# A change to a kernel

A Trainium2 kernel in raw Bass. Each change is traced through the code before it is run; then its result is given, and at the end why.

## The inputs

The reference program's inputs, by name, type and shape:

~~~text
L0_attn_X: float32 [32, 256, 128]
L0_attn_Wq: float32 [128, 1024]
L0_attn_bq: float32 [1024]
L0_attn_Wk: float32 [128, 1024]
L0_attn_Wv: float32 [128, 1024]
L0_attn_Wproj: float32 [1024, 128]
L0_attn_bproj: float32 [128]
L0_attn_Wr: float32 [128, 160]
L0_attn_br: float32 [160]
L0_attn_b_nd: float32 [10, 128]
L0_ffn_router_w: float32 [8, 128]
L0_ffn_w1: float32 [8, 512, 128]
L0_ffn_b1: float32 [8, 512]
L0_ffn_w2: float32 [8, 128, 512]
L0_ffn_b2: float32 [8, 128]
~~~

## The kernel

This version passes the check below. Parts that the changes do not touch are left out, as marked.

~~~python
from contextlib import ExitStack
import concourse.bass as bass
from concourse import mybir
ALU = mybir.AluOpType
ACT = mybir.ActivationFunctionType
AX_X = mybir.AxisListType.X
F32 = mybir.dt.float32
F32R = mybir.dt.float32r
U32 = mybir.dt.uint32
I32 = mybir.dt.int32
P = 128
BANK = 512
NEG = -1.0e9
BIG = 3.0e38
EPS = 1e-5
def at(start, size):
    return slice(start, start + size) if isinstance(start, int) else bass.ds(start, size)
def here(i, h, heads, start):
    return heads if h >= 0 else not isinstance(i, int) or i > start
def wait_from(engine, semaphore, value):
    if not isinstance(value, int) or value > 0:
        engine.wait_ge(semaphore, value)
def wait_apart(engine, semaphore, value, met):
    if isinstance(value, int):
        wait_from(engine, semaphore, value)
    else:
        value = engine.to_reg(value)
        engine.wait_ge(met, 1)
        engine.wait_ge(semaphore, value)
def build(nc, X, Wq, bq, Wk, Wv, Wproj, bproj, Wr, br, b_nd, router_w, w1, b1, w2, b2, out):
    B, T, E = X.shape
    NB, WIN = b_nd.shape
    H = Wr.shape[1] // NB
    DQ = Wq.shape[1] // H
    NX, FF, _ = w1.shape
    TILES = B * T // P
    PAIRS = H // 2
    QUADS = H // 4
    FC = FF // P
    BLOCKS = B * T // BANK
    PER = BANK // P
    TOP = 2
    PLACES = (TOP * B * T - NX) // BANK + NX
    HALF = B // 2
    GROUPS = H // PER
    RS = 3 * PER * NB
    RP = 2 * PER * NB
    SCALE = 1.0 / float(DQ) ** 0.5
    PB = 8
    LB = 4
    ROWS_AHEAD = 4
    assert E == P and WIN == P and T == 2 * P and 2 * DQ == P and FC == 4 and NX == 8 and H == 16
    ctx = ExitStack()
    with ctx:
        top = [((nc.sbuf_base + 31) // 32) * 32]
        def sb(name, shape, dt=F32):
            size = 4
            for n in shape[1:]:
                size *= n
            t = nc.alloc_sbuf_tensor_at(name, shape, dt, offset=top[0])
            top[0] += (size + 31) // 32 * 32
            return t
        def sem(name):
            return ctx.enter_context(nc.semaphore(name))
# ... lines 65 to 73 left out
        wv_lo = sb("wv_lo", [P, H * DQ], F32R)
        wproj = sb("wproj", [P, PAIRS, E])
        ident = sb("ident", [P, P])
        brev = sb("brev", [NB, WIN])
        place = sb("place", [P, TILES, TOP], U32)
        wtop = sb("wtop", [P, TILES, TOP])
        owner = sb("owner", [1, PLACES + 1], U32)
        shared = top[0]
        ROW1, ROW2 = 2 * FF + FC, FF + E
        w1s = sb("w1s", [P, NX, ROW1], F32R)
# ... lines 84 to 87 left out
        zero = sb("zero", [P, BANK])
        small_at = top[0]
        lg2 = sb("lg2", [P, TILES, NX])
        one2 = sb("one2", [P, TILES, NX])
# ... lines 92 to 115 left out
        rwT = sb("rwT", [P, NX])
        assert top[0] <= nc.sbuf_usable_end, (top[0], nc.sbuf_usable_end)
        prep_end = top[0]
        top[0] = small_at
        wqk_r = sb("wqk_r", [P, 2, H * DQ])
        top[0] = shared
        bq_bc = sb("bq_bc", [P, H * DQ])
        xn = sb("xn", [P, 2, PER, P])
        wr_r = sb("wr_r", [P, H * NB])
        stats = sb("stats", [P, TILES, 6])
        mean = sb("mean", [P, TILES])
        var = sb("var", [P, TILES])
        std = sb("std", [P, TILES])
        rstd = sb("rstd", [P, TILES])
        lgT = sb("lgT", [NX, BANK])
        rw_r = sb("rw_r", [NX, E])
        b_r = sb("b_r", [NB, WIN])
        brev_hi = sb("brev_hi", [NB, WIN], F32R)
        brev_lo = sb("brev_lo", [NB, WIN], F32R)
        bT = sb("bT", [P, NB])
        b1_r = sb("b1_r", [NX * FC, P])
        br_bc = sb("br_bc", [P, H * NB])
        flip = sb("flip", [P, P])
        assert top[0] <= shared + NX * ROW1 * 4, (top[0] - shared, NX * ROW1 * 4)
        top[0] = shared
        extra = sb("extra", [P, H, 2 * P])
        val = sb("val", [P, 2, H * DQ])
        rT0 = sb("rT0", [RS, GROUPS // 2, 2, T], F32R)
        probT = sb("probT", [P, 4, 3 * P])
        w2b = sb("w2b", [P, 2, ROW2])
        placed = sb("placed", [P, ROWS_AHEAD, PER, E])
        qk = sb("qk", [P, 2, 2, T])
        prob = sb("prob", [P, PB, 2 * P])
        low = sb("low", [P, LB, 2])
        total = sb("total", [P, PB, 2])
        inv = sb("inv", [P, PB, 2])
        at_now = sb("at_now", [P, PER, TOP], U32)
        between = top[0]
        gst = sb("gst", [P, 2, BANK])
        logit = sb("logit", [P, LB, 2 * P])
        r_raw = sb("r_raw", [RP, BANK])
        r_hi = sb("r_hi", [RP, BANK], F32R)
        r_lo = sb("r_lo", [RP, BANK], F32R)
        xrow = sb("xrow", [P, PER, E])
        headT = sb("headT", [P, 2, T])
        rT1 = sb("rT1", [RS, GROUPS // 2, 2, T], F32R)
        yget = sb("yget", [P, 2, PER, TOP, E])
        rT = (rT0, rT1)
        attention_end = top[0]
        top[0] = between
        xb_hi = sb("xb_hi", [P, 2, BANK], F32R)
        xb_lo = sb("xb_lo", [P, 2, BANK], F32R)
        hid = sb("hid", [P, 2, FC, BANK])
        yrow = sb("yrow", [P, 2, PER, E])
        assert top[0] <= attention_end
        top[0] = max(attention_end, prep_end)
        xq = sb("xq", [P, T])
        xq_hi = sb("xq_hi", [P, 2, T], F32R)
        xq_lo = sb("xq_lo", [P, 2, T], F32R)
        fill = sb("fill", [P, P])
        upto = sb("upto", [P, P])
        keep = sb("keep", [P, 3 * P])
        w1b = sb("w1b", [P, 2, ROW1], F32R)
        assert top[0] <= nc.sbuf_usable_end, top[0]
        ps = ctx.enter_context(nc.psum_tensor("ps", [P, 8, BANK], F32))
        ROW = 2 * P
        skew = nc.dram_tensor("skew", [2 * H * P * ROW], F32)
        xn_d = nc.dram_tensor("xn_d", [B * T, E], F32)
        x_place = nc.dram_tensor("x_place", [PLACES * BANK, E], F32)
        y_place = nc.dram_tensor("y_place", [PLACES * BANK, E], F32)
        w1_d = nc.dram_tensor("w1_d", [NX, P, ROW1], F32)
        w2_d = nc.dram_tensor("w2_d", [NX, P, ROW2], F32)
        def skew_rows(tile, head, count, first, size, pitch):
            return bass.AP(skew, (tile * H + head) * P * ROW + first,
                           [[pitch, P], [P * ROW, count], [1, size]])
        x_in = [sem(f"x_in{q}") for q in range(4)]
# ... lines 192 to 226 left out
        zeroed = sem("zeroed")
# ... lines 228 to 252 left out
        logit0_made = sem("logit0_made")
        g_made = [sem(f"g_made{t}") for t in range(2)]
        mean_psum = sem("mean_psum")
        centred = sem("centred")
# ... lines 257 to 261 left out
        r_copied = sem("r_copied")
        r_high = sem("r_high")
        r_low = sem("r_low")
        r_in = [sem(f"r_in{n}") for n in range(2)]
        skew_out = [sem(f"skew_out{n}") for n in range(2)]
        skew_in = [sem(f"skew_in{u}") for u in range(2 * GROUPS)]
        logit_made = sem("logit_made")
        prob_made = sem("prob_made")
# ... lines 270 to 278 left out
        PREP = [("w2", NX, False), ("small", 3, False), ("brev", 1, False), ("w1", NX, True)]
        FIRST, SPLITS_BEFORE = {}, []
# ... lines 281 to 287 left out
        PREP_GROUPS, PREP_SPLITS = n, s
        RING = 4
        XT_BANK, LGT_BANK, LG_BANK = (4, 5), 6, 7
        H_BANK, Y_BANK, XB_BANK = (0, 1, 2, 3), (4, 5), (7, 6)
        S_BANK, PT_BANK, KEY_BANK, HEAD_BANK, MISC_BANK = ((0, 1), (2, 3)), 4, 5, 6, 7
        QK_MEAN_BANK, WV_MEAN_BANK, WR_MEAN_BANK = (4, 5, 6, 7), (4, 5), 6
        UNITS = [(0, 0, "v", 0, 0, 0), (0, 1, "g", 2, 1, 0), (0, 2, "r", 0, 0, 1), (0, 3, "g", 3, 0, 0),
# ... lines 295 to 297 left out
        UNITS_FINAL = [unit for unit in UNITS if not unit[5]]
        START = [(kind, k, t) for _, _, kind, k, t, ahead in UNITS if ahead]
        POSITIONS_OWN = [(g, t) for _, _, kind, g, t, ahead in UNITS if kind == "g" and not ahead]
        POSITIONS_AHEAD = [(g, t) for _, _, kind, g, t, ahead in UNITS if kind == "g" and ahead]
        LAG = 2
        MOVES = (1, 1, 1, 2, 2, 2, 3, 3)
        MOVES_FINAL = (0, 0, 1, 1, 1, 1, 2, 2)
        def units_at(slot, place, more):
            table = UNITS if more else UNITS_FINAL
            return [(n, kind, k, t, ahead) for n, (at_slot, at_place, kind, k, t, ahead) in enumerate(table)
                    if at_slot == slot and at_place == place]
        def unit_taken(engine, kind, k, t, seq):
            if kind == "v":
                engine.wait_ge(val_made, 4 * seq + (2 * k + t + 1))
            elif kind == "r":
                engine.wait_ge(r_copied, seq + 1)
            else:
                engine.wait_ge(g_made[t], 4 * seq + (k + 1))
        block = ctx.enter_context(nc.Block())
        @block.sync
        def _(sp):
# ... lines 319 to 345 left out
            def keep_rows(k, u):
                wait_apart(sp, xn_made, k + 1, w2_in)
                sp.dma_start(xn_v[:, at(PER * k, PER), :], xn[:, u, :, :]).then_inc(xn_out[u], 16)
            zero_v = x_place[:, :].rearrange("(n p r) e -> n p (r e)", p=P, r=PER)
            def zero_places(n):
                sp.dma_start(zero_v[at(n, 1), :, :].rearrange("n p c -> p (n c)"), zero[:, :]).then_inc(zeroed, 16)
# ... lines 352 to 355 left out
            keep_rows(0, 0)
            keep_rows(1, 1)
            sp.wait_ge(brev_split, 2)
            sp.wait_ge(basis_zero, 1)
            for part, src in enumerate((brev_hi, brev_lo, brev_hi)):
                for n in range(PER):
                    row = (part * PER + n) * NB
                    sp.dma_start(basis[row:row + NB, n * P:(n + 1) * P].bitcast(F32),
                                 src[:, :].bitcast(F32)).then_inc(basis_in, 16)
            with sp.Fori(1, BLOCKS // 2) as kk:
                for u in range(2):
                    keep_rows(2 * kk + u, u)
                for n in range(per):
                    zero_places(kk * per + (PLACES - per * (BLOCKS // 2) + n))
            sp.wait_ge(prep_high, PREP_GROUPS)
            sp.wait_ge(prep_low, PREP_SPLITS)
            sp.wait_ge(b_put, 1)
            sp.dma_start(w1_d[:, :, :].rearrange("e p c -> p e c"), w1s[:, :, :].bitcast(F32)).then_inc(w_stored, 16)
            def write_unit(i, g, t):
                sp.wait_ge(g_made[t], 4 * i + (g + 1))
                wait_from(sp, skew_in[2 * g + t], i * 16)
                src = gst[:, t, :].rearrange("p (h j) -> p h j", h=PER)
                sp.dma_start(skew_rows(t, PER * g, PER, 0, P, ROW), src).then_inc(skew_out[t], 16)
                if t == 1:
                    sp.dma_start(skew_rows(t, PER * g, PER, P, P, ROW), src).then_inc(skew_out[t], 16)
            def read_unit(i, g, t):
                sp.wait_ge(skew_out[t], (i * GROUPS + g + 1) * 16 * (t + 1))
                wait_from(sp, logit_made, i * PAIRS + 2 * (g + 1) - PAIRS)
                dst, src = extra[:, PER * g:PER * g + PER, t * P:(t + 1) * P], skew_rows(t, PER * g, PER, P - 1, P, ROW - 1)
                sp.dma_start(dst, src).then_inc(skew_in[2 * g + t], 16)
            def positions(i, units):
                for n, (g, t) in enumerate(units):
                    write_unit(i, g, t)
                    if n > 0:
                        read_unit(i, *units[n - 1])
                read_unit(i, *units[-1])
            def spread_weights(seq):
                par = seq % 2
                sp.wait_ge(r_low, seq + 1)
                for t in range(2):
                    wait_from(sp, g_made[t], 4 * (seq - 1))
                for s, part in enumerate((r_hi, r_hi, r_lo)):
                    for a in range(2):
                        sp.dma_start(rT[par][s * PER * NB:(s + 1) * PER * NB, :, a, :].bitcast(F32),
                                     part[a * PER * NB:(a + 1) * PER * NB, :].bitcast(F32).rearrange("p (k q) -> p k q", q=T)
                                     ).then_inc(r_in[par], 16)
            def fetch_rows(i):
                wait_from(sp, spread, i * (PER * TOP * 16))
                sp.dma_start(xrow[:, :, :], xn_v[:, PER * i:PER * i + PER, :]).then_inc(xrow_in, 16)
            def sequence(i, more=True):
                write_unit(i, *POSITIONS_OWN[0])
                write_unit(i, *POSITIONS_OWN[1])
                read_unit(i, *POSITIONS_OWN[0])
                if more:
                    spread_weights(i + 1)
                read_unit(i, *POSITIONS_OWN[1])
                positions(i, POSITIONS_OWN[2:])
                if i >= HALF + 2:
                    store(i - HALF - 2)
                if more:
                    positions(i + 1, POSITIONS_AHEAD[:2])
                    if i == HALF - 1:
                        first_rows()
                    positions(i + 1, POSITIONS_AHEAD[2:])
                    if i + 1 < HALF:
                        fetch_rows(i + 1)
            out_v = out.rearrange("b (u p) e -> p (b u) e", p=P)
            def store(n):
                sp.wait_ge(added, 2 * TOP * (n + 1))
                sp.wait_ge(attn_added, QUADS * (2 * n + 2))
                sp.dma_start(out_v[:, PER * n:PER * n + PER, :], acc[:, PER * n:PER * n + PER, :]).then_inc(out_done, 16)
# ... lines 427 to 433 left out
            def first_weights(b, u, k):
                wait_apart(sp, hid_made, (b - 1) * FC, filled)
                e = sp.value_load(owner[0:1, at(b, 1)], min_val=0, max_val=NX - 1)
                sp.dma_start(w1b[:, u, :].bitcast(F32), w1_d[bass.ds(e, 1), :, :].rearrange("a p c -> p (a c)")
                             ).then_inc(w1b_in[u], 16)
            def second_weights(b, u, k):
                wait_apart(sp, y_made, b - 1, filled)
                e = sp.value_load(owner[0:1, at(b, 1)], min_val=0, max_val=NX - 1)
                sp.dma_start(w2b[:, u, :], w2_d[bass.ds(e, 1), :, :].rearrange("a p c -> p (a c)")
                             ).then_inc(w2b_in[u], 16)
            xp_v = x_place[:, :].rearrange("(u p) e -> p u e", p=P)
            yp_v = y_place[:, :].rearrange("(u p) e -> p u e", p=P)
            def block_rows(b, v):
                wait_apart(sp, xb_psum, b - (ROWS_AHEAD - 1), filled)
                sp.dma_start(placed[:, v, :, :], xp_v[:, at(PER * b, PER), :]).then_inc(rows_in[v], 16)
            def block_out(b, u, k):
                wait_apart(sp, y_made, b + 1, filled)
                sp.dma_start(yp_v[:, at(PER * b, PER), :], yrow[:, u, :, :]).then_inc(y_out[u], 16)
            def experts(b, u, v):
                if not isinstance(b, int) or b + 1 < PLACES:
                    first_weights(b + 1, 1 - u, None)
                if not isinstance(b, int) or b + 3 < PLACES:
                    block_rows(b + 3, (v + 3) % ROWS_AHEAD)
                if not isinstance(b, int) or b > 0:
                    second_weights(b, u, None)
                    block_out(b - 1, 1 - u, None)
            def first_rows():
                first_weights(0, 0, 0)
                second_weights(0, 0, 0)
                sp.wait_ge(spread, TILES * TOP * 16)
                for b in range(3):
                    block_rows(b, b)
# ... lines 466 to 472 left out
            for n in range(HALF - 2, HALF):
                store(n)
            sp.wait_ge(out_done, 16 * HALF)
        @block.gpsimd
        def _(pool):
# ... lines 478 to 515 left out
            def split_q(i, par):
                nc.gpsimd.tensor_tensor(xq[:, :], xnT[:, at(i * T, T)], one[:, :].broadcast_to([P, T]),
                                        ALU.add).then_inc(xq_plain, 1)
                wait_apart(pool, xq_plain, i + 1, const_made)
                nc.gpsimd.tensor_copy(xq_hi[:, par, :], xq[:, :]).then_inc(xq_made, 1)
                wait_apart(pool, xq_made, 2 * i + 1, const_made)
                nc.gpsimd.tensor_tensor(xq_lo[:, par, :], xq[:, :], xq_hi[:, par, :].bitcast(F32),
                                        ALU.subtract).then_inc(xq_made, 1)
            def round_weights(seq):
                pool.wait_ge(r_copied, seq + 1)
                if seq > 0:
                    pool.wait_ge(r_in[(seq - 1) % 2], (seq + 1) // 2 * 96)
                nc.gpsimd.tensor_copy(r_hi[:, :], r_raw[:, :]).then_inc(r_high, 1)
                pool.wait_ge(r_high, seq + 1)
                nc.gpsimd.tensor_tensor(r_lo[:, :], r_raw[:, :], r_hi[:, :].bitcast(F32), ALU.subtract).then_inc(r_low, 1)
            table_x = x_place[:, :]
            table_y = y_place[:, :]
            def move_row(way, n, par):
                t, k = n // TOP, n % TOP
                index = bass.IndirectOffsetOnAxis(at_now[:, t, k:k + 1], 0)
                if way is FORTH:
                    nc.gpsimd.indirect_dma_start(table_x, index, xrow[:, t, :], None).then_inc(spread, 16)
                else:
                    nc.gpsimd.indirect_dma_start(yget[:, par, t, k, :], None, table_y, index).then_inc(fetched[par], 16)
            def first_move(i, way):
# ... lines 541 to 543 left out
                else:
                    n = i - HALF
                    if n == 0:
                        pool.wait_ge(y_out[0], (PLACES + 1) // 2 * 16)
# ... lines 548 to 556 left out
            def moves_of(i, way, d, more):
                moves = MOVES_FINAL if i == HALF - 1 else MOVES
                return [n for n, at_d in enumerate(moves) if at_d == d]
            def norms(i, d, n):
                pair = 2 * d + n
                for h in (2 * pair % PB, 2 * pair % PB + 1):
                    nc.gpsimd.tensor_scalar(prob[:, h, 0:P], prob[:, h, 0:P], inv[:, h, 0:1], 1.0,
                                            ALU.mult, ALU.mult).then_inc(norm_made, 1)
                    nc.gpsimd.tensor_scalar(prob[:, h, P:], prob[:, h, P:], inv[:, h, 1:2], 1.0,
                                            ALU.mult, ALU.mult).then_inc(norm_made, 1)
            def sequence(i, par, way, start, heads=True, more=True):
                for d in range(QUADS if heads else LAG):
                    if d == 0 and heads and more:
                        wait_from(pool, s_psum, i * PAIRS)
                        split_q(i + 1, 1 - par)
                    moves = moves_of(i, way, d, more) if heads else []
                    for n in moves[:1] if d > 0 else []:
                        if n == 0:
                            first_move(i, way)
                        move_row(way, n, i % 2)
                    if here(i, d - 1, heads, start):
                        pool.wait_ge(inv_made, i * QUADS + d)
                        norms(i, d - 1, 0)
                        norms(i, d - 1, 1)
                    for n in moves[1:] if d > 0 else moves:
                        if n == 0:
                            first_move(i, way)
                        move_row(way, n, i % 2)
                    if d == 0 and heads and more:
                        round_weights(i + 1)
            FORTH, BACK = "forth", "back"
            pool.wait_ge(xnT_made, 1)
            split_q(0, 0)
            round_weights(0)
            pool.wait_ge(w_stored, 32)
            pool.wait_ge(zeroed, PLACES * 16)
            pool.wait_ge(route, 2)
            for i in range(B):
                sequence(i, i % 2, FORTH if i < HALF else BACK, 0, more=i + 1 < B)
            sequence(B, 0, BACK, 0, heads=False, more=False)
        @block.scalar
        def _(act):
            def prep_copy(g, dst, src, scale=1.0):
                act.wait_ge(prep_made, g + 1)
                nc.scalar.activation(dst, src, ACT.Copy, scale=scale).then_inc(prep_high, 1)
            def bank(g, parts=P, cols=BANK):
                return ps[0:parts, g % RING, 0:cols]
            g = FIRST["w2"]
            for e in range(NX):
                prep_copy(g + e, w2s[:, e, 0:FF], bank(g + e))
            g = FIRST["small"]
            prep_copy(g, rwT[:, :], bank(g, P, NX))
            prep_copy(g + 1, bT[:, :], bank(g + 1, P, NB))
            prep_copy(g + 2, b1T[:, :], bank(g + 2, P, NX * FC))
            prep_copy(FIRST["brev"], brev[:, :], bank(FIRST["brev"], NB, WIN), -1.0)
            for w, scale in enumerate((1.0, -SCALE)):
                act.wait_ge(qk_centred, 3 if w == 0 else 5)
                nc.scalar.activation(wqk_hi[:, w, :], wqk_r[:, w, :], ACT.Copy, scale=scale).then_inc(qk_high, 1)
            act.wait_ge(var_ready, 1)
            nc.scalar.activation(std[:, :], var[:, :], ACT.Sqrt).then_inc(std_ready, 1)
            for k in range(2):
                act.wait_ge(xnT_psum, k + 1)
                nc.scalar.copy(xnT[:, k * BANK:(k + 1) * BANK], ps[:, XT_BANK[k % 2], :]).then_inc(xnT_made, 1)
            with act.Fori(1, BLOCKS // 2) as kk:
                for u in range(2):
                    act.wait_ge(xnT_psum, 2 * kk + (u + 1))
                    nc.scalar.copy(xnT[:, at((2 * kk + u) * BANK, BANK)],
                                   ps[:, XT_BANK[u], :]).then_inc(xnT_made, 1)
            for u in range(2):
                act.wait_ge(xn_out[u], BLOCKS // 2 * 16)
            for e in range(NX):
                prep_copy(FIRST["w1"] + e, w1s[:, e, 0:FF], bank(FIRST["w1"] + e))
            act.wait_ge(route, 1)
            nc.scalar.activation(ex[:, :], m2[:, :], ACT.Exp).then_inc(route_exp, 1)
            def values(count, seq, half, tile):
                act.wait_ge(misc_psum, count + 1)
                wait_from(act, head_psum, (seq - 1) * QUADS + (half + 1) * QUADS // 2)
                nc.scalar.copy(val[:, tile, half * BANK:(half + 1) * BANK], ps[:, MISC_BANK, :]).then_inc(val_made, 1)
            def weights(count, seq):
                act.wait_ge(misc_psum, count + 1)
                wait_from(act, r_low, seq)
                nc.scalar.copy(r_raw[:, :], ps[0:RP, MISC_BANK, :]).then_inc(r_copied, 1)
            def positions(count, seq, g, t):
                act.wait_ge(misc_psum, count + 1)
                wait_from(act, skew_out[t], (seq * GROUPS + g) * 16 * (t + 1))
                nc.scalar.copy(gst[:, t, :], ps[:, MISC_BANK, :]).then_inc(g_made[t], 1)
            def unit(count, kind, k, t, seq):
                if kind == "v":
                    values(count, seq, k, t)
                elif kind == "r":
                    weights(count, seq)
                else:
                    positions(count, seq, k, t)
            def keys(i, pair):
                act.wait_ge(key_psum, i * PAIRS + pair + 1)
                wait_from(act, s_psum, i * PAIRS + pair - 1)
                nc.scalar.copy(qk[:, pair % 2, :, :].rearrange("p n k -> p (n k)"),
                               ps[:, KEY_BANK, :]).then_inc(key_made, 1)
            def exponentials(i, pair, t):
                cols = slice(t * P, (t + 1) * P)
                act.wait_ge(logit0_made if t == 0 else logit_made, i * PAIRS + pair + 1)
                if t == 0:
                    wait_from(act, pT_psum, i * PAIRS + pair + 1 - PB // 2)
                for h in (2 * pair, 2 * pair + 1):
                    ins = nc.scalar.activation(prob[:, h % PB, cols], logit[:, h % LB, cols], ACT.Exp,
                                               scale=-1.0, bias=low[:, h % LB, t:t + 1],
                                               accum_out=total[:, h % PB, t:t + 1])
                if t == 1:
                    ins.then_inc(prob_made, 1)
            def heads_out(i, quad):
                act.wait_ge(head_psum, i * QUADS + (quad + 1))
                wait_from(act, out_psum, i * QUADS + quad)
                nc.scalar.copy(headT[:, :, :].rearrange("p n t -> p (n t)"),
                               ps[:, HEAD_BANK, :]).then_inc(head_made, 1)
            def sequence(i, start, heads=True, more=True):
                def units(d, place):
                    for n, kind, k, t, ahead in units_at(d, place, more) if heads else []:
                        unit(len(START) + i * len(UNITS) + n, kind, k, t, i + ahead)
                for d in range(QUADS if heads else LAG):
                    to_come = heads and (d + 1 < QUADS or more)
                    later = (i, 2 * (d + 1)) if d + 1 < QUADS else (i + 1, 0)
                    units(d, 0)
                    if to_come:
                        keys(*later)
                    if heads:
                        exponentials(i, 2 * d, 0)
                    if here(i, d - 2, heads, start):
                        heads_out(i, d - 2)
                    units(d, 1)
                    if heads:
                        exponentials(i, 2 * d, 1)
                    units(d, 2)
                    if to_come:
                        keys(later[0], later[1] + 1)
                    units(d, 3)
                    if heads:
                        exponentials(i, 2 * d + 1, 0)
                        exponentials(i, 2 * d + 1, 1)
            def experts(b, u, k):
                if not isinstance(b, int) or b + 1 < PLACES:
                    high_part(b + 1, 1 - u)
                for c in range(FC):
                    if c == 0:
                        wait_from(act, y_psum, b - 1)
                        act.wait_ge(w1b_in[u], 16 * k + 16)
                    act.wait_ge(hid_psum, b * FC + c + 1)
                    nc.scalar.activation(hid[:, u, c, :], ps[:, H_BANK[c], :], ACT.Gelu,
                                         bias=w1b[:, u, 2 * FF + c:2 * FF + c + 1].bitcast(F32)).then_inc(hid_made, 1)
            def high_part(b, u):
                act.wait_ge(xb_psum, b + 1)
                wait_from(act, hid_psum, (b - 1) * FC)
                nc.scalar.copy(xb_hi[:, u, :], ps[:, XB_BANK[u], :]).then_inc(xb_high, 1)
            for n, (kind, k, t) in enumerate(START):
                unit(n, kind, k, t, 0)
            keys(0, 0)
            keys(0, 1)
            for i in range(B):
                if i == HALF:
                    for t in range(2):
                        act.wait_ge(skew_out[t], (HALF * GROUPS + 3 - t) * 16 * (t + 1))
                    high_part(0, 0)
                    for b in range(PLACES):
# ... lines 719 to 722 left out
        def _(dve):
            chain = [0]
            def link(ins):
                chain[0] += 1
                ins.then_inc(route_chain, 1)
                dve.wait_ge(route_chain, chain[0])
            GRP = 8
# ... lines 730 to 770 left out
            dve.wait_ge(centred, 4)
            def low_part(g, dst, hi, src, scale):
                dve.wait_ge(prep_high, g + 1)
                nc.vector.scalar_tensor_tensor(out=dst, in0=src, scalar=scale, in1=hi, op0=ALU.mult,
                                               op1=ALU.subtract).then_inc(prep_low, 1)
# ... lines 776 to 792 left out
            def norm_block(k, u, half):
                wait_from(dve, xnT_psum, k - 1)
                wait_from(dve, xn_out[u], half * 16)
                for n in range(PER):
                    ins = nc.vector.tensor_scalar(
                        xn[:, u, n, :], acc[:, at(PER * k + n, 1), :].rearrange("p a b -> p (a b)"),
                        mean[:, at(PER * k + n, 1)], rstd[:, at(PER * k + n, 1)],
                        ALU.subtract, ALU.mult)
                ins.then_inc(xn_made, 1)
            def logits_T(k):
                dve.wait_ge(lgT_psum, k + 1)
                wait_from(dve, lg_psum, k)
                nc.vector.tensor_copy(lgT[:, :], ps[0:NX, LGT_BANK, :]).then_inc(lgT_made, 1)
            def logits(k):
                dve.wait_ge(lg_psum, k + 1)
                nc.vector.tensor_copy(lg[:, at(PER * k, PER), :],
                                      ps[:, LG_BANK, 0:PER * NX].rearrange("p (t e) -> p t e", t=PER)
                                      ).then_inc(lg_made, 1)
            def norm_step(k, u, kk):
                norm_block(k + 1, 1 - u, kk)
                logits(k - 2)
                logits_T(k - 1)
# ... lines 815 to 837 left out
            def over(v):
                return v[:, :].unsqueeze(2).broadcast_to(wide)
# ... lines 840 to 901 left out
            def copy_probs(i, pair):
                h = 2 * pair % 4
                dve.wait_ge(pT_psum, i * PAIRS + pair + 1)
                wait_from(dve, head_psum, i * QUADS + pair // 2)
                src = ps[:, PT_BANK, :].rearrange("p (n k) -> p n k", n=2)
                nc.vector.tensor_tensor(probT[:, h:h + 2, 0:2 * P], src, keep[:, 0:2 * P].unsqueeze(1).broadcast_to([P, 2, 2 * P]),
                                        ALU.mult)
                nc.vector.tensor_tensor(probT[:, h:h + 2, 2 * P:], src[:, :, P:], keep[:, 2 * P:].unsqueeze(1).broadcast_to([P, 2, P]),
                                        ALU.mult).then_inc(pT_made, 1)
            def bias_sums(i, pair):
                b = S_BANK[pair % 2][0]
                dve.wait_ge(s_psum, i * PAIRS + pair + 1)
                wait_from(dve, prob_made, i * PAIRS + pair + 1 - LB // 2)
                for t in range(2):
                    if t == 1:
                        nc.vector.copy_predicated(ps[:, b:b + 2, P:2 * P], upto[:, :].bitcast(U32).unsqueeze(1).broadcast_to([P, 2, P]),
                                                  ps[:, b:b + 2, 2 * P:3 * P]).then_inc(logit_merged, 1)
                        dve.wait_ge(logit_merged, i * PAIRS + pair + 1)
                    cols = slice(t * P, (t + 1) * P)
                    for n in range(2):
# ... lines 922 to 926 left out
            def inverses(i, quad):
                h = 4 * quad % PB
                dve.wait_ge(prob_made, i * PAIRS + 2 * quad + 2)
                wait_from(dve, norm_made, 8 * (i * QUADS + quad - 1))
                nc.vector.reciprocal(inv[:, h:h + 4, :], total[:, h:h + 4, :]).then_inc(inv_made, 1)
            def sequence(i, start, heads=True, more=True):
                for d in range(QUADS if heads else LAG):
                    if here(i, d - 1, heads, start):
                        inverses(i, d - 1)
                    if heads:
                        for t in range(2):
                            dve.wait_ge(skew_in[2 * d + t], (i + 1) * 16)
                        bias_sums(i, 2 * d)
                    if here(i, d - 1, heads, start):
                        copy_probs(i, 2 * (d - 1))
                    if heads:
                        bias_sums(i, 2 * d + 1)
                    if here(i, d - 1, heads, start):
                        copy_probs(i, 2 * (d - 1) + 1)
                    if here(i, d - 2, heads, start):
                        add_heads(i, d - 2)
                    if i > HALF and heads:
                        add_rows(i - HALF - 1, d)
            def add_heads(i, quad):
                dve.wait_ge(out_psum, i * QUADS + (quad + 1))
                wait_from(dve, attn_added, i * QUADS + quad)
                seq = i if quad >= 0 else i - 1
                x = acc[:, 2 * seq:2 * seq + 2, :]
                nc.vector.tensor_tensor(x, ps[:, HEAD_BANK, 0:2 * E].rearrange("p (t e) -> p t e", t=2), x,
                                        ALU.add).then_inc(attn_added, 1)
# ... lines 957 to 966 left out
                                                         scalar=wtop[:, PER * n + t, k:k + 1], in1=x,
                                                         op0=ALU.mult, op1=ALU.add)
                ins.then_inc(added, 1)
            def low_x(b, u):
                dve.wait_ge(xb_high, b + 1)
                wait_from(dve, hid_psum, (b - 1) * FC)
                nc.vector.tensor_tensor(xb_lo[:, u, :], ps[:, XB_BANK[u], :], xb_hi[:, u, :].bitcast(F32),
                                        ALU.subtract).then_inc(xb_low, 1)
            def block_y(b, u, k):
                dve.wait_ge(y_psum, b + 1)
                wait_from(dve, y_out[u], k * 16)
                nc.vector.tensor_tensor(yrow[:, u, :, :], ps[:, Y_BANK[u], :].rearrange("p (t e) -> p t e", t=PER),
                                        w2b[:, u, FF:ROW2].unsqueeze(1).broadcast_to([P, PER, E]),
                                        ALU.add).then_inc(y_made, 1)
            def experts(b, u, k):
                if not isinstance(b, int) or b + 1 < PLACES:
                    low_x(b + 1, 1 - u)
                if not isinstance(b, int) or b > 0:
                    block_y(b - 1, 1 - u, k if u == 1 else k - 1)
            for i in range(B):
                if i == HALF:
                    dve.wait_ge(prob_made, HALF * PAIRS)
                    low_x(0, 0)
                    for b in range(PLACES):
                        experts(b, b % 2, b // 2)
                    block_y(PLACES - 1, (PLACES - 1) % 2, (PLACES - 1) // 2)
                sequence(i, 0, more=i + 1 < B)
            sequence(B, 0, heads=False, more=False)
            for d in range(2 * TOP):
                add_rows(HALF - 1, d)
        @block.tensor
        def _(pe):
            def room(g):
                if g >= RING:
                    pe.wait_ge(prep_high, g - RING + 1)
                    done = SPLITS_BEFORE[g - RING + 1]
                    if done:
                        pe.wait_ge(prep_low, done)
                return g % RING
            pe.wait_ge(const_made, 5)
            pe.wait_ge(w2_in, 16)
            for e in range(NX):
                b = room(FIRST["w2"] + e)
# ... lines 1010 to 1012 left out
            pe.wait_ge(small_in, 112)
            for k, (src, rows, cols) in enumerate(((rw_r, NX, E), (b_r, NB, WIN), (b1_r, NX * FC, P))):
                b = room(FIRST["small"] + k)
                nc.tensor.transpose(ps[0:cols, b, 0:rows], src[:, :], ident[0:rows, 0:rows]).then_inc(prep_made, 1)
            b = room(FIRST["brev"])
            pe.wait_ge(prep_high, FIRST["small"] + 2)
# ... lines 1019 to 1032 left out
            def turn(k, u):
                pe.wait_ge(xn_made, k + 1)
                wait_from(pe, xnT_made, k - 1)
                for n in range(PER):
                    mm = nc.tensor.transpose(ps[:, XT_BANK[u], n * P:(n + 1) * P], xn[:, u, n, :], ident[:, :])
                mm.then_inc(xnT_psum, 1)
            def router(k):
                pe.wait_ge(xnT_made, k + 1)
                wait_from(pe, lgT_made, k)
                nc.tensor.matmul(ps[0:NX, LGT_BANK, :], rwT[:, :], xnT[:, at(k * BANK, BANK)],
                                 start=True, stop=True).then_inc(lgT_psum, 1)
            def router_back(k):
                wait_apart(pe, lgT_made, k + 1, const_made)
                wait_apart(pe, lg_made, k, const_made)
                for n in range(PER):
                    mm = nc.tensor.transpose(ps[:, LG_BANK, n * NX:(n + 1) * NX], lgT[:, n * P:(n + 1) * P],
                                             ident[0:NX, 0:NX])
                mm.then_inc(lg_psum, 1)
# ... lines 1051 to 1054 left out
            def router_pair(kk):
                for u in range(2):
                    turn(2 * kk + u, u)
                    router_back(2 * kk + (u - 2))
                    router(2 * kk + (u - 1))
# ... lines 1060 to 1073 left out
            def product(dst, parts, start=True, stop=True):
                (a_hi, a_lo), (b_hi, b_lo) = parts
                nc.tensor.matmul(dst, a_hi, b_hi, start=start, stop=False)
                nc.tensor.matmul(dst, a_hi, b_lo, start=False, stop=False)
                return nc.tensor.matmul(dst, a_lo, b_hi, start=False, stop=stop)
# ... lines 1079 to 1083 left out
            def turn_x(b, v, turn):
                if isinstance(b, int) and b == 1:
                    pe.wait_ge(attn_added, HALF * QUADS - 2)
                pe.wait_ge(rows_in[v], 16 * turn + 16)
                wait_from(pe, xb_low, b - 1)
                for t in range(PER):
                    mm = nc.tensor.transpose(ps[:, XB_BANK[v % 2], t * P:(t + 1) * P], placed[:, v, t, :], ident[:, :])
                mm.then_inc(xb_psum, 1)
            def expert_in(b, u, k):
                pe.wait_ge(w1b_in[u], 16 * k + 16)
                pe.wait_ge(xb_low, b + 1)
                for c in range(FC):
                    wait_from(pe, hid_made, (b - 1) * FC + c + 1)
                    f = slice(c * P, (c + 1) * P)
                    product(ps[:, H_BANK[c], :], ((w1b[:, u, f], w1b[:, u, FF + c * P:FF + (c + 1) * P]),
                                                  (xb_hi[:, u, :], xb_lo[:, u, :]))).then_inc(hid_psum, 1)
            def expert_out(b, u, k):
                pe.wait_ge(hid_made, (b + 1) * FC)
                pe.wait_ge(w2b_in[u], 16 * k + 16)
                wait_from(pe, y_made, b - 1)
                for t in range(PER):
                    for c in range(FC):
                        mm = nc.tensor.matmul(ps[:, Y_BANK[u], t * P:(t + 1) * P], hid[:, u, c, t * P:(t + 1) * P],
                                              w2b[:, u, c * P:(c + 1) * P], start=(c == 0), stop=(c == FC - 1))
                mm.then_inc(y_psum, 1)
            def experts(b, u, k, v, turn):
                if not isinstance(b, int) or b + 1 < PLACES:
                    turn_x(b + 1, (v + 1) % ROWS_AHEAD, turn + (v + 1) // ROWS_AHEAD)
                expert_in(b, u, k)
                if not isinstance(b, int) or b > 0:
                    expert_out(b - 1, 1 - u, k if u == 1 else k - 1)
# ... lines 1115 to 1117 left out
            pe.wait_ge(basis_in, 3 * PER * 16)
            def unit(kind, n, tile, seq):
                par = seq % 2
                x = (xq_hi[:, par, :], xq_lo[:, par, :])
                if kind == "v":
                    rows, cols = slice(tile * P, (tile + 1) * P), slice(n * BANK, (n + 1) * BANK)
                    mm = product(ps[:, MISC_BANK, :], ((x[0][:, rows], x[1][:, rows]),
                                                       (wv_hi[:, cols], wv_lo[:, cols])))
                elif kind == "r":
                    pe.wait_ge(xq_made, 2 * seq + 2)
                    for k in range(2):
                        cols = slice(k * RP, (k + 1) * RP)
                        mm = product(ps[0:RP, MISC_BANK, k * T:(k + 1) * T], ((wr_hi[:, cols], wr_lo[:, cols]), x))
                else:
                    pe.wait_ge(r_in[par], (seq // 2 + 1) * 96)
                    mm = nc.tensor.matmul(ps[:, MISC_BANK, :], rT[par][:, n // 2, n % 2, tile * P:(tile + 1) * P], basis[:, :],
                                          start=True, stop=True)
                mm.then_inc(misc_psum, 1)
            def units(i, d, place, more):
                table = UNITS if more else UNITS_FINAL
                for n, kind, k, t, ahead in units_at(d, place, more):
                    if n >= 1:
                        _, _, kind0, k0, t0, ahead0 = table[n - 1]
                        unit_taken(pe, kind0, k0, t0, i + ahead0)
                    else:
                        unit_taken(pe, *START[-1], i)
                    unit(kind, k, t, i + ahead)
            def keys(i, pair):
                wait_from(pe, key_made, i * PAIRS + pair)
                x = (xq_hi[:, i % 2, :], xq_lo[:, i % 2, :])
                cols = slice(pair * P, (pair + 1) * P)
                for w in range(2):
                    mm = product(ps[:, KEY_BANK, w * T:(w + 1) * T], ((wqk_hi[:, w, cols], wqk_lo[:, w, cols]), x))
                mm.then_inc(key_psum, 1)
            def turn_probs(i, pair):
                pe.wait_ge(norm_made, 4 * (i * PAIRS + pair + 1))
                wait_from(pe, pT_made, i * PAIRS + pair)
                for n in range(2):
                    for k in range(2):
                        a = (2 * n + k) * P
                        mm = nc.tensor.transpose(ps[:, PT_BANK, a:a + P],
                                                 prob[:, (2 * pair + n) % PB, k * P:(k + 1) * P], ident[:, :])
                mm.then_inc(pT_psum, 1)
            def logits(i, quad):
                for pair in (2 * quad, 2 * quad + 1):
                    pe.wait_ge(key_made, i * PAIRS + pair + 1)
                    wait_from(pe, logit_made, i * PAIRS + pair - 1)
                    for q, k, cols in ((slice(P, T), slice(0, T), slice(P, 3 * P)), (slice(0, P), slice(0, P), slice(0, P))):
                        for n in range(2):
                            rows = slice(DQ * n, DQ * n + DQ)
                            mm = nc.tensor.matmul(ps[:, S_BANK[pair % 2][n], cols], qk[rows, pair % 2, 0, q],
                                                  qk[rows, pair % 2, 1, k], start=True, stop=True)
                    mm.then_inc(s_psum, 1)
            def values(i, quad):
                if quad == 0:
                    pe.wait_ge(val_made, 4 * i + 2)
                if quad == -2:
                    pe.wait_ge(val_made, 4 * i)
                pe.wait_ge(pT_made, i * PAIRS + 2 * quad + 2)
                wait_from(pe, attn_added, i * QUADS + quad)
                for pair in range(2):
                    for s in range(2):
                        q = slice(pair * T, (pair + 1) * T) if s == 0 else slice(pair * T + P, (pair + 1) * T)
                        p = slice(0, T) if s == 0 else slice(T, 3 * P)
                        for n in range(2):
                            hh = 4 * quad + 2 * pair + n
                            v = hh % H * DQ
                            mm = nc.tensor.matmul(ps[DQ * n:DQ * n + DQ, HEAD_BANK, q],
                                                  val[:, s, v:v + DQ], probT[:, hh % 4, p],
                                                  start=(s == 0), stop=(s == 1), skip_group_check=True)
                mm.then_inc(head_psum, 1)
            def outputs(i, quad):
                pe.wait_ge(head_made, i * QUADS + (quad + 1))
                for t in range(2):
                    for pair in range(2):
                        mm = nc.tensor.matmul(ps[:, HEAD_BANK, t * E:(t + 1) * E],
                                              headT[:, pair, t * P:(t + 1) * P],
                                              wproj[:, (2 * quad + pair) % PAIRS, :],
                                              start=(pair == 0), stop=(pair == 1))
                mm.then_inc(out_psum, 1)
            def sequence(i, start, heads=True, more=True):
                for d in range(QUADS if heads else LAG):
                    to_come = heads and (d + 1 < QUADS or more)
                    later = (i, 2 * (d + 1)) if d + 1 < QUADS else (i + 1, 0)
                    if to_come:
                        keys(*later)
                    if heads:
                        units(i, d, 0, more)
                        logits(i, d)
                    if here(i, d - 2, heads, start):
                        values(i, d - 2)
                    if heads:
                        units(i, d, 1, more)
                    if here(i, d - 1, heads, start):
                        turn_probs(i, 2 * (d - 1))
                    if to_come:
                        keys(later[0], later[1] + 1)
                    if heads:
                        units(i, d, 2, more)
                    if here(i, d - 2, heads, start):
                        outputs(i, d - 2)
                    if heads:
                        units(i, d, 3, more)
                    if here(i, d - 1, heads, start):
                        turn_probs(i, 2 * (d - 1) + 1)
# ... lines 1223 to 1230 left out
            for i in range(B):
                if i == HALF:
                    unit_taken(pe, *START[-1], HALF)
                    turn_x(0, 0, 0)
                    pe.wait_ge(logit_made, HALF * PAIRS)
                    pe.wait_ge(pT_made, HALF * PAIRS - 2)
                    pe.wait_ge(key_made, HALF * PAIRS + 2)
                    for b in range(PLACES):
                        experts(b, b % 2, b // 2, b % ROWS_AHEAD, b // ROWS_AHEAD)
# ... lines 1240 to 1243 left out
_INS = ['L0_attn_X', 'L0_attn_Wq', 'L0_attn_bq', 'L0_attn_Wk', 'L0_attn_Wv', 'L0_attn_Wproj', 'L0_attn_bproj',
        'L0_attn_Wr', 'L0_attn_br', 'L0_attn_b_nd', 'L0_ffn_router_w', 'L0_ffn_w1', 'L0_ffn_b1', 'L0_ffn_w2', 'L0_ffn_b2']
_OUTS = [((32, 256, 128), 'float32')]
def kernel(**inputs):
# ... lines 1248 to 1253 left out
    for name in _INS:
        a = _np.ascontiguousarray(inputs[name])
        arrays[f"in_{name}_dram"] = a
        args.append(nc.dram_tensor(f"in_{name}_dram", a.shape, _mybir.dt.from_np(a.dtype), kind="ExternalInput").ap())
    for i, (shape, dtype) in enumerate(_OUTS):
        dt = _mybir.dt.from_np(_np.dtype(dtype))
        args.append(nc.dram_tensor(f"out_{i}_dram", shape, dt, kind="ExternalOutput").ap())
# ... lines 1261 to 1265 left out
~~~

## The check

Each version is built for the chip and then run in the instruction-level simulator with its race detector on. The run must end, and the outputs must be finite and agree with the reference within bounds. A version can fail by a data race, a semaphore race, a deadlock, NaN or inf, wrong values, a read of memory that it has not written, or a refusal by the build. The simulator fills memory that was never written with NaN and refuses most reads of bytes that still belong to an earlier tile. The race detector takes semaphore waits and drains, with what follows from them, as order. Queue order serves between TensorE's matmuls and transposes, except in the row-tile case below; on another engine it does not order a compute instruction's write after an earlier compute instruction's read, whatever the distance. It also counts as data races, when nothing orders them, two engines on one PSUM bank and 32-partition quadrant, reads included; two matmuls from different row tiles of one tiling mode into one bank and quadrant; and two Pool instructions in which different Q7 cores both read or both write the same 16 partitions, the cores being counted from each operand's start partition. A wait on an engine's compute instruction covers its earlier compute instructions. Most reads of SBUF or PSUM bytes last written under another tensor's name are refused, padding included.

## Change 1, to the kernel above

~~~diff
--- before.py
+++ after.py
@@ -144,14 +144,12 @@
         probT = sb("probT", [P, 4, 3 * P])
         w2b = sb("w2b", [P, 2, ROW2])
         placed = sb("placed", [P, ROWS_AHEAD, PER, E])
-        qk = sb("qk", [P, 2, 2, T])
-        prob = sb("prob", [P, PB, 2 * P])
         low = sb("low", [P, LB, 2])
         total = sb("total", [P, PB, 2])
         inv = sb("inv", [P, PB, 2])
         at_now = sb("at_now", [P, PER, TOP], U32)
         between = top[0]
-        gst = sb("gst", [P, 2, BANK])
+        gst = sb("gst", [P, 4, BANK])
         logit = sb("logit", [P, LB, 2 * P])
         r_raw = sb("r_raw", [RP, BANK])
         r_hi = sb("r_hi", [RP, BANK], F32R)
@@ -161,13 +159,16 @@
         rT1 = sb("rT1", [RS, GROUPS // 2, 2, T], F32R)
         yget = sb("yget", [P, 2, PER, TOP, E])
         rT = (rT0, rT1)
+        between_end = top[0]
+        qk = sb("qk", [P, 2, 2, T])
+        prob = sb("prob", [P, PB, 2 * P])
         attention_end = top[0]
         top[0] = between
         xb_hi = sb("xb_hi", [P, 2, BANK], F32R)
         xb_lo = sb("xb_lo", [P, 2, BANK], F32R)
         hid = sb("hid", [P, 2, FC, BANK])
         yrow = sb("yrow", [P, 2, PER, E])
-        assert top[0] <= attention_end
+        assert top[0] <= between_end
         top[0] = max(attention_end, prep_end)
         xq = sb("xq", [P, T])
         xq_hi = sb("xq_hi", [P, 2, T], F32R)
@@ -374,7 +375,7 @@
             def write_unit(i, g, t):
                 sp.wait_ge(g_made[t], 4 * i + (g + 1))
                 wait_from(sp, skew_in[2 * g + t], i * 16)
-                src = gst[:, t, :].rearrange("p (h j) -> p h j", h=PER)
+                src = gst[:, 2 * (g % 2) + t, :].rearrange("p (h j) -> p h j", h=PER)
                 sp.dma_start(skew_rows(t, PER * g, PER, 0, P, ROW), src).then_inc(skew_out[t], 16)
                 if t == 1:
                     sp.dma_start(skew_rows(t, PER * g, PER, P, P, ROW), src).then_inc(skew_out[t], 16)
@@ -587,9 +588,9 @@
             FORTH, BACK = "forth", "back"
             pool.wait_ge(xnT_made, 1)
             split_q(0, 0)
-            round_weights(0)
             pool.wait_ge(w_stored, 32)
             pool.wait_ge(zeroed, PLACES * 16)
+            round_weights(0)
             pool.wait_ge(route, 2)
             for i in range(B):
                 sequence(i, i % 2, FORTH if i < HALF else BACK, 0, more=i + 1 < B)
@@ -638,8 +639,8 @@
                 nc.scalar.copy(r_raw[:, :], ps[0:RP, MISC_BANK, :]).then_inc(r_copied, 1)
             def positions(count, seq, g, t):
                 act.wait_ge(misc_psum, count + 1)
-                wait_from(act, skew_out[t], (seq * GROUPS + g) * 16 * (t + 1))
-                nc.scalar.copy(gst[:, t, :], ps[:, MISC_BANK, :]).then_inc(g_made[t], 1)
+                wait_from(act, skew_out[t], (seq * GROUPS + g - 1) * 16 * (t + 1))
+                nc.scalar.copy(gst[:, 2 * (g % 2) + t, :], ps[:, MISC_BANK, :]).then_inc(g_made[t], 1)
             def unit(count, kind, k, t, seq):
                 if kind == "v":
                     values(count, seq, k, t)
@@ -985,7 +986,8 @@
                     block_y(b - 1, 1 - u, k if u == 1 else k - 1)
             for i in range(B):
                 if i == HALF:
-                    dve.wait_ge(prob_made, HALF * PAIRS)
+                    for t in range(2):
+                        dve.wait_ge(skew_out[t], (HALF * GROUPS + 3 - t) * 16 * (t + 1))
                     low_x(0, 0)
                     for b in range(PLACES):
                         experts(b, b % 2, b // 2)
~~~

### Trace

1. Hunks in order.
 - `qk` and `prob` leave the place after `placed`. `gst` grows from 2 to 4 slots; with `qk` and `prob` gone from in front, every tensor from `low` to `yget` moves.
 - `qk` and `prob` reappear after `yget`. The alias assert now uses `between_end`.
 - `write_unit` reads `gst` slot `2 * (g % 2) + t`.
 - Pool's `round_weights(0)` moves behind the `w_stored` and `zeroed` waits.
 - ACT's `positions` waits `skew_out[t]` one write less and writes the slot `2 * (g % 2) + t`.
 - DVE's wait on `prob_made` before `low_x(0, 0)` becomes two waits on `skew_out`.

2. Layout in bytes from `shared`.
 - `extra` 16384, `val` to 24576, `rT0` to 28672, `probT` to 34816, `w2b` to 39936, `placed` to 48128. `low`, `total`, `inv` and `at_now` add 192, so `between` = 48320.
 - New: `gst` 48320–56512, `logit` –60608, `r_raw` –62656, `r_hi` –64704, `r_lo` –66752, `xrow` –68800, `headT` –70848, `rT1` –74944, `yget` –83136, `qk` –87232, `prob` –95424.
 - Expert set: `xb_hi` 48320–52416, `xb_lo` –56512, `hid` –72896, `yrow` –76992. The assert 76992 <= 83136 holds.
 - In the old layout `between` was 60608 and `yrow` lay at 85184–89280, wholly inside `yget` (83136–91328). Now `yrow` u=0 is 72896–74944, the second half of `rT1`, and u=1 is the first 2048 bytes of `yget`.
 - `attention_end` grows by 4096. The total cannot be formed, since many allocations are left out.

3. Is the slot index right? `g` 0..3 gives slots 0/1, 2/3, 0/1, 2/3 for t 0/1. Four groups per sequence keep the parity across sequences. ACT and SP use the same expression. Write number n = 4*seq+g reuses the slot of n-2, and `(seq * GROUPS + g - 1) * 16 * (t + 1)` asks for writes 0..n-2 complete. For n = 0 and 1 the value is negative or 0 and `wait_from` skips it; n = 2 asks for 16 (t=0) or 32 (t=1). The count is right.

4. Can a later write's increments meet that wait early? The unit table is partly left out. The constant `3 - t` at HALF fits own units (2,1), (3,0), (3,1) and ahead units (0..2,0), (0..1,1). In `sequence`, write (3,1) follows `read_unit` of (2,1), which waits for the full `skew_out[1]` count. In `positions`, write n follows the read of n-2. With t alternating, at most one write per t is in flight, so no increment of n-1 exists until n-2 is whole. No semaphore race appears in the printed lines.

5. DVE lost `prob_made`. Which reads did that wait protect? It protected ACT's reads of `logit`, which `xb_lo` used to overlay. `xb_lo` now overlays `gst` slots 2 and 3, whose DMA readers are counted by `skew_out[t]` at `(HALF * GROUPS + 3 - t) * 16 * (t + 1)`, that is, all writes issued so far. `logit` now lies under `hid` u=0, written by ACT itself, and ACT queue order does not order a write after a read. The chain is ACT `high_part(0, 0)` with `then_inc(xb_high, 1)`, issued after all exponentials; `dve.wait_ge(xb_high, b + 1)`; `xb_low`; PE `expert_in`; `hid_psum`; ACT Gelu. A wait on a compute instruction covers its engine's earlier compute instructions, so the old exponentials are covered.

6. Does the return to attention hold for `gst` and `logit`? ACT's `gst` write waits `misc_psum` from a PE unit issued after the experts, which covers PE's reads of `xb_hi` and `xb_lo`. DVE's first `logit` write waits `s_psum` ≥ HALF*PAIRS+1, also a PE instruction after the experts, covering the reads of `hid`. `headT` waits a `head_psum` raised after them. These close.

7. Is `hid` safe over `r_raw`, `r_hi`, `r_lo` and `xrow` on the way in? PE's ahead units of sequence 16 wait `r_in[par]`, which covers the DMA readers of `r_hi` and `r_lo`. `first_rows` waits `spread` at TILES*TOP*16, and `rows_in` carries that to PE. These close.

8. Prep. Moving `round_weights(0)` puts `r_hi` and `r_lo` behind the stores and the zero fill. ACT's first `gst` writes follow through `r_low`, `spread_weights`, `r_in` and PE. `w_stored` and `zeroed` rise from earlier SP work that needs no `r_low` in the printed lines, so no cycle is seen. `r_raw` at 60608 is written by ACT before that point; what lay there depends on lines 84–87, which are left out, so that stays undecided.

9. Is the new overlap of `yrow` with `rT1` ordered on the way out? HALF = 16 and PLACES = (16384-8)//512+8 = 39, so the last block is 38, with u = 0. Its `block_out` makes a DMA read of `yrow[:, 0]` with `.then_inc(y_out[u], 16)`, the twentieth on `y_out[0]`. Next SP enters `sequence(16)` and issues `spread_weights(17)`, par = 1. That writes `rT[1][..., :, a, :]`, and index k=1 of the third-to-last dim occupies 72896–74944, exactly `yrow` u=0, on the partitions of RS.

10. Waits in front of that write: `sp.wait_ge(r_low, seq + 1)` = 18 and `g_made[t]` ≥ 64. Follow `r_low` back. Pool `round_weights(17)` runs at d == 0 of sequence 16 and waits `r_copied` 18 and `r_in[0]`. ACT's copy waits `misc_psum` and `r_low` 17. PE's unit waits `xq_made` and taken units. None waits `y_out`.

11. Who does wait on the last `y_out[0]`? DVE's `block_y(38, 0, 19)` waits 19*16, covering only blocks 0..36. Pool's `first_move` waits `(PLACES + 1) // 2 * 16` = 320, but `MOVES` starts at 1, so that stands at d = 1, behind `round_weights(17)` at d = 0. SP's skew waits count other DMAs. Both DMAs are issued by SP. The Trainium skill's page on DMA says that two DMAs through one queue are not ordered and that only the completion semaphore orders them, so issue order does not help.

12. Correction of scope: a `y_out` wait in SP lines 466–472 would close this. In the old layout only Pool's fetch into `yget` followed `yrow`, and Pool waits itself, so nothing printed calls for one. `yrow` u=1 under `yget` is still met by Pool's `first_move`, partly left out.

13. Forecast: slots, counts and the replaced DVE wait should hold. The fault expected first is the unordered pair at sequence 16, the last `block_out` reading `yrow` u=0 against `spread_weights(17)` writing `rT1`. The detector works from order, so timing cannot hide it. Space and the hidden prep lines are lesser risks. A data race is forecast.

Verdict before the run: it fails with a data race (chance of passing: 12 in 100).

### Result

The version passed the check. It also gave the right result on a Trainium2 chip.

## Why change 1 passed

A near version failed with a data race:

~~~text
RaceCondition: Single-core race (core 0)
WRITE(r_hi_133) without proper synchronization with prior op READ(zero_70) that updates zeroed to 624, but this WRITE only waited on zeroed >= 560. The prior op is SDMA packets on HWDGE queue of SP (qSPDynamicHW) engines 0,1,2,3,4,5,6,7,8,9,10,11,12,13,14,15 (#83 on engine 0).
Prior Instruction I-265 :  SP DMACopy out=[dt.float32@x_place_set:R[SP_tmp_263][[512, 128], [1, 512]], R64[SP_bcreg1_lo:SP_bcreg1_hi]] in=[dt.float32@zero_70_set:[[512, 128], [1, 512]], R64[SP_bcreg1_lo:SP_bcreg1_hi]] queue=qSPDynamicHW mode=Copy oob_is_err=True cce_op=AluOpType.bypass single_packet=False ant_dge_precooked=True  update:S[zeroed]+=16
[cut]
~~~

From that version to this one:

~~~diff
--- before.py
+++ after.py
@@ -145,6 +145,4 @@
         w2b = sb("w2b", [P, 2, ROW2])
         placed = sb("placed", [P, ROWS_AHEAD, PER, E])
-        qk = sb("qk", [P, 2, 2, T])
-        prob = sb("prob", [P, PB, 2 * P])
         low = sb("low", [P, LB, 2])
         total = sb("total", [P, PB, 2])
@@ -162,4 +160,7 @@
         yget = sb("yget", [P, 2, PER, TOP, E])
         rT = (rT0, rT1)
+        between_end = top[0]
+        qk = sb("qk", [P, 2, 2, T])
+        prob = sb("prob", [P, PB, 2 * P])
         attention_end = top[0]
         top[0] = between
@@ -168,5 +169,5 @@
         hid = sb("hid", [P, 2, FC, BANK])
         yrow = sb("yrow", [P, 2, PER, E])
-        assert top[0] <= attention_end
+        assert top[0] <= between_end
         top[0] = max(attention_end, prep_end)
         xq = sb("xq", [P, T])
@@ -588,7 +589,7 @@
             pool.wait_ge(xnT_made, 1)
             split_q(0, 0)
-            round_weights(0)
             pool.wait_ge(w_stored, 32)
             pool.wait_ge(zeroed, PLACES * 16)
+            round_weights(0)
             pool.wait_ge(route, 2)
             for i in range(B):
~~~

The riskiest new overlap is `yrow` slot 0 on the second half of `rT1`. Block 38's `block_out` reads it, and `spread_weights(17)` then writes it. Between them `read_unit(16, 2, 1)` runs `sp.wait_ge(skew_out[t], (i * GROUPS + g + 1) * 16 * (t + 1))`, here 67*32 = 2144. That needs a `write_unit` issued after `block_out` on the same SP queue. Both DMAs span 128 partitions, hence all 16 engines. The Trainium skill's DMA page states the rule: a semaphore increment lands only after every earlier write of that engine, so the `block_out` data, and its reads, are finished.

The near version's message fits this rule. It credits `zeroed >= 560`, 35 of 39 fills, though Pool had not yet waited on `zeroed`. The likely source is ACT's `xn_out` wait, which covers fills queued before the last `keep_rows`.

There `r_hi` lay at 74944–76992 from `shared`, over `zero`, and `round_weights(0)` ran before `pool.wait_ge(zeroed, PLACES * 16)`. This version puts that wait first and moves `r_hi` to 62656–64704, away from `zero`. Either alone should remove the named pair (not run separately). In the passing kernel `r_hi` and `r_lo` ended at 74944, short of the reported `r_hi`.

The trace in hindsight. Step 11 went wrong: "SP's skew waits count other DMAs." It assumed that a semaphore proves only its own DMA, and took the page's remark that two DMAs through one queue are not ordered as the whole rule. The same page makes the increment strongly ordered behind earlier writes of its engine. Printed `sequence` shows `write_unit(16, 2, 1)`, then `read_unit(16, 2, 1)` waiting for 2144 before `spread_weights(17)`; that SP runs the experts before `sequence(16)` is not printed and is inferred, as in step 9; 128 partitions give 16 engines for both DMAs. Step 13 therefore ranked a closed pair as the fault, so the passing version does not have it.

The addresses in steps 2 and 9 recount correctly. Step 8 recorded the moved `round_weights(0)` but never asked which stores and fills its new place protects against, which is where the near version broke. The bytes under `r_raw` stay undecided from the printed lines.

To carry over. When buffers are re-overlaid, check whether a full wait on a later DMA of the same queue, spread over all the engines of the earlier one, stands before the reuse: it also covers the earlier DMA. Fills that SP queues after that later DMA stay uncovered by it, and a compute write over their source needs their own wait, or such a full wait on a DMA queued behind them.
